# A change to a kernel

A Trainium2 kernel in raw Bass. Each change is traced through the code before it is run; then its result is given, and at the end why.

## The inputs

From the reference program:

~~~python
kernel_name = 'mk_gnn_preln_d2_gnn_r32_9eaa1b'
~~~

The reference program's inputs, by name, type and shape:

~~~text
x: float32 [50000, 128]
src: int32 [25000]
dst: int32 [25000]
edge_weight: float32 [25000]
L0_gnn_W1: float32 [257, 128]
L0_gnn_b1: float32 [128]
L0_gnn_W2: float32 [128, 128]
L0_gnn_b2: float32 [128]
L0_gnn_U1: float32 [256, 128]
L0_gnn_c1: float32 [128]
L0_gnn_U2: float32 [128, 128]
L0_gnn_c2: float32 [128]
L1_gnn_W: float32 [128, 128]
L1_gnn_bias: float32 [128]
L1_gnn_gamma: float32 [128]
L1_gnn_beta: float32 [128]
~~~

## The kernel

This version passes the check below. Parts that the changes do not touch are left out, as marked.

~~~python
from contextlib import ExitStack
import concourse.bass as bass
from concourse import mybir
F32 = mybir.dt.float32
BF16 = mybir.dt.bfloat16
# ... lines 6 to 11 stand in the diff
G = P * J
LN_EPS = 1e-5
BN_EPS = 1e-5
SLOPE = 0.01
XW = D + 3
MEAN, SCALE, DINV = D, D + 1, D + 2
RESTART = 1e30
def gnn_kernel(nc, x, src, dst, w, W1, b1, W2, b2, U1, c1, U2, c2, W, bias, gamma, beta, out):
    N = x.shape[0]
    E = src.shape[0]
    EG = -(-E // G)
    ET = EG * J
    NG = -(-N // G)
    LAST_BASE = N - G
    DOUBLE = ((NG - 1) * G - LAST_BASE) // J
    assert NG == 2 * EG and EG % 2 == 1 and ((NG - 1) * G - LAST_BASE) % J == 0
    EC = 2 * P
    EQ = EG * G // EC
    EFULL = E // EC
    EREST = E - EFULL * EC
# ... lines 32 to 37 stand in the diff
    acte_d = nc.dram_tensor("acte_d", (EG * P, G), F32, kind="Internal").ap()
    pen_d = nc.dram_tensor("pen_d", (EG, G), F32, kind="Internal").ap()
    keep_d = nc.dram_tensor("keep_d", (EG, G), F32, kind="Internal").ap()
    share_d = nc.dram_tensor("share_d", (EG, G), F32, kind="Internal").ap()
    w_d = nc.dram_tensor("w_d", (EQ, 9, EC), BF16, kind="Internal").ap()
    def rows(table, t, width):
        if isinstance(t, int):
            base = min(t * G, LAST_BASE)
            part = table[base:base + G, 0:width]
        else:
            part = table[bass.ds(t * G, G), 0:width]
        return part.rearrange("(p j) f -> p (j f)", j=J)
    def block_rows(table, t):
        return table[bass.ds(t * P, P), :] if not isinstance(t, int) else table[t * P:(t + 1) * P, :]
    def cols(t, n):
        return bass.ds(t * n, n) if not isinstance(t, int) else slice(t * n, (t + 1) * n)
    ctx = ExitStack()
    with ctx:
        def sb(name, shape, dt=F32):
            return ctx.enter_context(nc.sbuf_tensor(name, shape, dt))
        def sem(name):
            return ctx.enter_context(nc.semaphore(name))
        def sems(name, n=2):
            return [sem(f"{name}{k}") for k in range(n)]
# ... lines 62 to 70 left out
        eps_col, one_col = sb("eps_col", [P, 1]), sb("one_col", [P, 1])
        c2_row = sb("c2_row", [1, G])
# ... lines 73 to 82 left out
        hg = ring("hg", [P, G])
        hs, hd = ring("hs", [P, G]), ring("hd", [P, G], 4)
        ze, ms = ring("ze", [P, G]), ring("ms", [P, G])
        scan = ring("scan", [P, G])
        keepb = ring("keepb", [P, G], 4)
        wrow = ring("wrow", [9, G], 2, BF16)
        zr = ring("zr", [P, G])
        xe = ring("xe", [P, J * XW], 4)
        get_idx = ring("get_idx", [P, 2 * J], 4, I32)
        put_idx = ring("put_idx", [P, J], 4, I32)
        xn = ring("xn", [P, G], 8)
        hn = ring("hn", [P, G], 4)
        tn = ring("tn", [P, G])
        zn = ring("zn", [P, G], 4)
# ... lines 97 to 100 left out
        bank = [ctx.enter_context(nc.psum_tensor(f"bank{k}", [P, 512], F32)) for k in range(8)]
        any_late = sb("any_late", [1, 1], I32)
        setup_ctx = ExitStack()
        def tmp(name, shape, dt=F32):
            return setup_ctx.enter_context(nc.sbuf_tensor(name, shape, dt))
        def tmp_ring(name, shape, n=2, dt=F32):
            return [tmp(f"{name}{k}", shape, dt) for k in range(n)]
        dst_a, prev_a, next_a, src_a = (tmp(n, [P, EC], I32) for n in ("dst_a", "prev_a", "next_a", "src_a"))
        w_a = tmp("w_a", [P, EC])
        pen_a, keep_a, local_a, allkeep_a, count_a, put_a = (
            tmp(n, [P, EC]) for n in ("pen_a", "keep_a", "local_a", "allkeep_a", "count_a", "put_a"))
        srcf_a, dstf_a, same_a = tmp("srcf_a", [P, EC]), tmp("dstf_a", [P, EC]), tmp("same_a", [P, EC])
        ones_a, zeros_a = tmp("ones_a", [P, EC]), tmp("zeros_a", [P, EC])
        ends_r = tmp("ends_r", [1, 2 * EQ])
        carry_r = tmp("carry_r", [1, EQ + 1])
        carry_c = tmp("carry_c", [P, 1])
        share_a, deg_a = tmp("share_a", [P, EC]), tmp("deg_a", [P, EC])
# ... lines 118 to 123 stand in the diff
        s_edges = sem("s_edges")
        bound_i, bound_f = tmp("bound_i", [P, 1], I32), tmp("bound_f", [P, 1])
        above_a, late_a, now_a = (tmp(n, [P, EC]) for n in ("above_a", "late_a", "now_a"))
        s_bound = sem("s_bound")
        s_late = sem("s_late")
        islate_a = tmp("islate_a", [P, EC])
        lates_r, upto_r = tmp("lates_r", [1, EC]), tmp("upto_r", [1, EC])
        s_flag = sem("s_flag")
        s_split = sem("s_split")
        s_deg = sem("s_deg")
# ... lines 134 to 152 left out
        def wait(eng, signal, value):
            if not isinstance(value, int) or value > 0:
                eng.wait_ge(signal, value)
        def hold(eng, signal, value):
            if not isinstance(value, int) or value > 0:
                eng.wait_ge(signal, value)
                eng.sem_inc(s_held, 1)
        def steps(eng, n, step, first=8, last=1):
            assert first % 4 == 0 and (n - last) % 4 == 0
            for i in range(first):
                step(i, i % 4, i // 4)
            with eng.Fori(first // 4, (n - last) // 4) as h:
                for k in range(4):
                    step(4 * h + k, k, h)
            for i in range(n - last, n):
                step(i, i % 4, i // 4)
        def back(n, i, k, h):
            return i - n, (k - n) % 4, h + (k - n) // 4
        def there(i):
            return not isinstance(i, int) or 0 <= i < EG
# ... lines 173 to 176 left out
        a_get = sems("a_get", 4)
        a_gi = sem("a_gi")
        a_tr = sem("a_tr")
        a_ge = sem("a_ge")
        def gather(g, i, k, h):
            hold(g, a_tr, i - 3)
            hold(g, a_ge, i - 3)
            g.tensor_copy(get_idx[k][:, 0:J], src_t[:, cols(i, J)]).then_inc(a_gi, 1)
            g.tensor_copy(get_idx[k][:, J:2 * J], dst_t[:, cols(i, J)]).then_inc(a_gi, 1)
            hold(g, a_gi, 2 * i + 2)
            for j in range(2 * J):
                g.indirect_dma_start(
# ... lines 189 to 194 stand in the diff
                g.memset(dst_a[:, :], N).then_inc(s_blank, 1)
                g.memset(prev_a[:, :], -1).then_inc(s_blank, 1)
# ... lines 197 to 226 stand in the diff
                sp.wait_ge(s_dv, 6)
                sp.dma_start(share_d.rearrange("s (h c) -> (s h) c", c=EC), share_a[0:EQ, :]).then_inc(s_masks, 16)
                sp.wait_ge(s_weights, 16 * N_WEIGHTS)
            @block.scalar
            def _(act):
                for to, of in weight_loads:
                    act.dma_start(to, of).then_inc(s_weights, 16)
                act.wait_ge(s_arr, 12)
                nc.scalar.activation(deg_a[0:EQ, :], count_a[0:EQ, :], ACT.Sqrt, bias=one_col[0:EQ, :]).then_inc(s_deg, 1)
                act.wait_ge(s_tv, 5)
                nc.scalar.activation(dinv_t[:, :], count_t[:, :], ACT.Sqrt, bias=one_col[:, :]).then_inc(s_deg, 1)
            @block.vector
            def _(dve):
                v = nc.vector
                def indices(k, to):
                    dve.wait_ge(s_tr, k + 1)
                    v.tensor_copy(to[:, :].rearrange("p (q h) -> p h q", h=2),
                                  bank[2 + k][:, 0:2 * EQ].rearrange("p (h q) -> p h q", h=2)).then_inc(s_tv, 1)
                v.memset(ones_a[:, :], 1.0).then_inc(s_fill, 1)
                v.memset(zeros_a[:, :], 0.0).then_inc(s_fill, 1)
                v.memset(eps_col[:, :], LN_EPS).then_inc(s_fill, 1)
# ... lines 248 to 254 stand in the diff
                dve.wait_ge(s_dv, 1)
                v.tensor_scalar(pen_a[q, :], same_a[q, :], RESTART, None, ALU.mult).then_inc(s_arr, 1)
                v.tensor_scalar(keep_a[q, :], same_a[q, :], 0.0, None, ALU.is_equal).then_inc(s_arr, 1)
                dve.wait_ge(s_arr, 2)
                v.tensor_tensor_scan(local_a[q, :], keep_a[q, :], ones_a[q, :], 0.0, ALU.mult, ALU.add).then_inc(s_arr, 1)
                v.tensor_tensor_scan(allkeep_a[q, :], keep_a[q, :], zeros_a[q, :], 1.0, ALU.mult, ALU.add).then_inc(s_arr, 1)
                v.tensor_copy(srcf_a[q, :], src_a[q, :]).then_inc(s_arr, 1)
                v.tensor_copy(dstf_a[q, :], dst_a[q, :]).then_inc(s_arr, 1)
                v.tensor_copy(count_a[q, :], next_a[q, :]).then_inc(s_arr, 1)
                dve.wait_ge(s_arr, 7)
                v.tensor_tensor(same_a[q, :], count_a[q, :], dstf_a[q, :], ALU.is_equal).then_inc(s_arr, 1)
                dve.wait_ge(s_arr, 8)
                v.scalar_tensor_tensor(out=put_a[q, :], in0=same_a[q, :], scalar=float(NOWHERE), in1=dstf_a[q, :],
                                       op0=ALU.mult, op1=ALU.add).then_inc(s_arr, 1)
# ... lines 269 to 273 left out
                v.tensor_scalar(above_a[q, :], dstf_a[q, :], bound_f[q, :], float(NOWHERE),
                                ALU.is_ge, ALU.mult).then_inc(s_late, 1)
                dve.wait_ge(s_late, 2)
                dve.wait_ge(s_arr, 9)
                v.scalar_tensor_tensor(out=late_a[q, :], in0=put_a[q, :], scalar=float(NOWHERE), in1=above_a[q, :],
                                       op0=ALU.add, op1=ALU.subtract).then_inc(s_late, 1)
                v.tensor_tensor(now_a[q, :], put_a[q, :], above_a[q, :], ALU.add).then_inc(s_late, 1)
                dve.wait_ge(s_late, 4)
                v.tensor_scalar(islate_a[q, :], late_a[q, :], float(N), None, ALU.is_lt).then_inc(s_late, 1)
                dve.wait_ge(s_ends, 1)
                v.tensor_copy(ends_r[:, :], bank[0][0:1, 0:2 * EQ]).then_inc(s_arr, 1)
                dve.wait_ge(s_arr, 10)
                v.tensor_tensor_scan(carry_r[:, 1:EQ + 1], ends_r[:, EQ:2 * EQ], ends_r[:, 0:EQ], 0.0,
                                     ALU.mult, ALU.add).then_inc(s_arr, 1)
                dve.wait_ge(s_carry, 1)
                v.tensor_copy(carry_c[q, :], bank[1][q, 0:1]).then_inc(s_dv, 1)
                dve.wait_ge(s_dv, 2)
                v.scalar_tensor_tensor(out=count_a[q, :], in0=allkeep_a[q, :], scalar=carry_c[q, :], in1=local_a[q, :],
                                       op0=ALU.mult, op1=ALU.add).then_inc(s_arr, 1)
                for k, to in ((2, put_t), (3, late_t), (4, count_t)):
                    indices(k, to)
                dve.wait_ge(s_flag, 1)
                v.tensor_copy(lates_r[:, :], bank[7][0:1, 0:EC]).then_inc(s_flag, 1)
                dve.wait_ge(s_flag, 2)
                v.tensor_tensor_scan(upto_r[:, :], ones_a[0:1, :], lates_r[:, :], 0.0, ALU.mult, ALU.add).then_inc(s_flag, 1)
                dve.wait_ge(s_flag, 3)
                v.tensor_copy(any_late[:, :], upto_r[:, EC - 1:EC]).then_inc(s_flag, 1)
                dve.wait_ge(s_deg, 2)
                v.reciprocal(dinv_t[:, :], dinv_t[:, :]).then_inc(s_dv, 1)
                v.reciprocal(share_a[q, :], deg_a[q, :]).then_inc(s_dv, 1)
                dve.wait_ge(s_dv, 4)
                v.tensor_tensor(deg_a[q, :], share_a[q, :], same_a[q, :], ALU.mult).then_inc(s_dv, 1)
                dve.wait_ge(s_dv, 5)
                v.tensor_tensor(share_a[q, :], share_a[q, :], deg_a[q, :], ALU.subtract).then_inc(s_dv, 1)
                for tile in x1n:
                    v.memset(tile[:, :].rearrange("p (j a) -> p j a", a=XW)[:, :, DINV], 1.0).then_inc(s_fill, 1)
            @block.tensor
            def _(pe):
                def transposed(k, of):
                    for h in range(2):
# ... lines 314 to 319 stand in the diff
                    last = nc.tensor.matmul(bank[0][0:1, k * EQ:(k + 1) * EQ], of[0:EQ, EC - 1:EC],
                                            ident[0:EQ, 0:EQ], start=True, stop=True)
                last.then_inc(s_ends, 1)
                pe.wait_ge(s_arr, 6)
                transposed(0, srcf_a)
                transposed(1, dstf_a)
                pe.wait_ge(s_arr, 11)
                nc.tensor.matmul(bank[1][0:EQ, 0:1], carry_r[:, 0:EQ], ones_row[:, 0:1],
                                 start=True, stop=True).then_inc(s_carry, 1)
                pe.wait_ge(s_late, 4)
                transposed(2, now_a)
# ... lines 331 to 334 left out
                nc.tensor.matmul(bank[7][0:1, 0:EC], one_col[0:EQ, :], islate_a[0:EQ, :],
# ... lines 336 to 339 left out
        def late_rows(g, table, of, width, landing, signal, indexed):
            g.wait_ge(s_flag, 4)
            late = g.value_load(any_late[0:1, 0:1])
            with g.If(late > 0):
                with g.Fori(0, EG) as i:
                    g.dma_start(landing[:, :], block_rows(of, i)).then_inc(signal, 16)
                    g.tensor_copy(put_idx[0][:, :], late_t[:, cols(i, J)]).then_inc(indexed, 1)
                    hold(g, signal, 80 * i + 16)
                    hold(g, indexed, EG + i + 1)
                    for j in range(J):
                        g.indirect_dma_start(
                            out=table[:, :], in_=landing[:, j * width:(j + 1) * width],
                            out_offset=bass.IndirectOffsetOnAxis(ap=put_idx[0][:, j:j + 1], axis=0),
                            in_offset=None, bounds_check=N - 1, oob_is_err=False).then_inc(signal, 16)
                    hold(g, signal, 80 * i + 80)
        v, s, mm, tr = nc.vector, nc.scalar, nc.tensor.matmul, nc.tensor.transpose
        a_mask = sems("a_mask", 4)
        a_w = sems("a_w")
        a_put = sems("a_put", 4)
        a_lin = sems("a_lin", 4)
        a_x = sems("a_x", 8)
        a_x1 = sems("a_x1", 4)
# ... lines 362 to 379 left out
        with nc.Block() as block:
            @block.gpsimd
            def _(g):
                def scatter(i, k, h):
                    hold(g, a_put[k], 64 * h)
                    g.tensor_copy(put_idx[k][:, :], put_t[:, cols(i, J)]).then_inc(a_pi, 1)
# ... lines 386 to 389 left out
                    for j in range(J):
                        g.indirect_dma_start(
                            out=x1_d[:, :], in_=xe[k][:, j * XW:(j + 1) * XW],
                            out_offset=bass.IndirectOffsetOnAxis(ap=put_idx[k][:, j:j + 1], axis=0),
                            in_offset=None, bounds_check=N - 1, oob_is_err=False).then_inc(a_put[k], 16)
                def step(i, k, h):
                    if not isinstance(i, int) or i > 0:
                        gather(g, i, k, h)
                    if there(back(6, i, k, h)[0]):
                        scatter(*back(6, i, k, h))
# ... lines 400 to 408 left out
            def _(sp):
# ... lines 410 to 413 left out
                def step(i, k, h):
                    if not isinstance(i, int) or i > 1:
                        nodes(i, k)
                    k2 = k % 2
                    wait(sp, a_scan, i - 3)
                    sp.dma_start(keepb[k][:, :], pen_d[cols(i, 1), :].to_broadcast([P, G])).then_inc(a_mask[k], 16)
                    wait(sp, a_hid, i - 1)
                    sp.dma_start(wrow[k2][:, :], w_d[cols(i, 2), :, :].rearrange("h r c -> r h c"))\
                      .then_inc(a_w[k2], 16)
# ... lines 423 to 425 left out
                for n in range(3):
                    sp.dma_start(c2_three[n:n + 1, :], c2_parts[n][:, :]).then_inc(s_masks, 16)
                    for m in range(3):
                        sp.dma_start(w1w9[3 * m + n:3 * m + n + 1, :], w1w_parts[n][:, :]).then_inc(s_masks, 16)
                        sp.dma_start(w_d[:, 3 * n + m, :], w_parts[n][0:EQ, :]).then_inc(s_masks, 16)
# ... lines 431 to 433 left out
            def _(dve):
                q = slice(0, EQ)
                def finish(i, k, h):
# ... lines 437 to 442 left out
                    v.tensor_copy(edge_rows[:, :, DINV], dinv_t[:, cols(i, J)]).then_inc(a_fe, 1)
# ... lines 444 to 446 left out
                def add_edges(i, k, h):
# ... lines 448 to 450 left out
                    v.tensor_tensor(by_tile(xe[k], XW)[:, :, 0:D], by_tile(BX[0], D),
                                    xg[k][:, G:2 * G].rearrange("p (j a) -> p j a", a=D),
                                    ALU.add).then_inc(a_ge, 1)
                def add_nodes(i, k, h):
                    for d in range(2):
# ... lines 456 to 458 left out
                        v.tensor_tensor(by_tile(x1n[k4], XW)[:, :, 0:D], by_tile(BX[1 + d], D),
                                        by_tile(xn[2 * k + d], D), ALU.add).then_inc(a_ne, 1)
# ... lines 461 to 474 left out
                def scan_step(i, k, h):
# ... lines 476 to 479 left out
                    v.tensor_tensor_scan(
                        scan[k % 2][:, :], keepb[k][:, :], ms[k % 2][:, :],
                        -RESTART if isinstance(i, int) and i == 0 else scan[1 - k % 2][:, G - 1:G],
                        ALU.add, ALU.max).then_inc(a_scan, 1)
# ... lines 484 to 498 left out
                def normalise(i, k, h):
# ... lines 500 to 504 left out
                    v.scalar_tensor_tensor(out=nb0[k2][:, :], in0=mv0[k2][:, J:4 * J, 0], scalar=-1.0,
                                           in1=rs0[k2][:, J:4 * J], op0=ALU.mult, op1=ALU.mult).then_inc(a_nb, 1)
# ... lines 507 to 511 left out
                def step(i, k, h):
                    if there(i):
                        normalise(i, k, h)
                    if there(back(2, i, k, h)[0]):
                        add_edges(*back(2, i, k, h))
                        add_nodes(*back(2, i, k, h))
                    if there(back(1, i, k, h)[0]):
                        scan_step(*back(1, i, k, h))
                    if there(back(-1, i, k, h)[0]):
                        statistics(*back(-1, i, k, h))
                    if there(back(3, i, k, h)[0]):
                        finish(*back(3, i, k, h))
                    if there(back(-1, i, k, h)[0]):
                        moments(*back(-1, i, k, h))
                    if there(back(2, i, k, h)[0]):
                        statistics1(*back(2, i, k, h))
                v.memset(ones_bf[:, :], 1.0).then_inc(s_fill, 1)
                dve.wait_ge(s_weights, 16 * N_WEIGHTS)
                for n, (of, parts, rest) in enumerate((
# ... lines 531 to 535 left out
                    v.tensor_copy(parts[0], of).then_inc(s_split, 1)
                    dve.wait_ge(s_split, 5 * n + 1)
                    v.tensor_tensor(rest[0], of, parts[0], ALU.subtract).then_inc(s_split, 1)
# ... lines 539 to 541 left out
                    v.tensor_tensor(rest[1], rest[0], parts[1], ALU.subtract).then_inc(s_split, 1)
# ... lines 543 to 550 left out
            def _(act):
# ... lines 552 to 559 left out
                def store(i, k, h):
                    wait(act, a_fe, i + 1)
                    act.dma_start(block_rows(xe_d, i), xe[k][:, :]).then_inc(a_lin[k], 16)
# ... lines 563 to 598 left out
                def step(i, k, h):
                    k2 = k % 2
                    if there(back(1, i, k, h)[0]):
                        message_bias(*back(1, i, k, h))
                    if there(back(3, i, k, h)[0]):
                        deviations1(*back(3, i, k, h))
                    if there(i):
                        wait(act, a_nb, i + 1)
                        wait(act, a_tr, i - 1)
                        normalise(hg[k2], xg[k][:, G:2 * G], k, 0).then_inc(a_dnorm, 1)
                        node_normalise(i, k, 0)
                        wait(act, a_tr, i + 1)
                        wait(act, a_hid, i - 1)
                        s.activation(hs[k2][:, :], BT[0][:, :], ACT.Relu)
                        wait(act, a_pre, i - 3)
                        s.activation(hd[k][:, :], BT[1][:, :], ACT.Relu).then_inc(a_relu, 1)
                        node_normalise(i, k, 1)
                    if there(back(1, i, k, h)[0]):
                        node_hidden(*back(1, i, k, h)[:2], 0)
                        node_hidden(*back(1, i, k, h)[:2], 1)
                    if there(i):
                        wait(act, a_hid, i + 1)
                        wait(act, a_msg, i - 1)
                        s.activation(ze[k2][:, :], BZ[:, :], ACT.Relu, bias=b1c[:, :]).then_inc(a_ze, 1)
                    if there(i):
                        node_relu(i, k, 0)
                        node_relu(i, k, 1)
                    if there(back(-1, i, k, h)[0]):
                        deviations(*back(-1, i, k, h))
                    if there(back(1, i, k, h)[0]):
                        update_relu(*back(1, i, k, h))
                    if there(back(3, i, k, h)[0]):
                        store(*back(3, i, k, h))
# ... lines 632 to 639 left out
            def _(pe):
# ... lines 641 to 655 left out
                def pre(i, k, h):
                    wait(pe, a_scan, i + 1)
                    wait(pe, a_ze, min(i + 2, EG) if isinstance(i, int) else i + 2)
# ... lines 659 to 673 left out
                def step(i, k, h):
                    k2 = k % 2
                    if there(back(2, i, k, h)[0]):
                        update(*back(2, i, k, h))
                    if there(i):
                        wait(pe, a_norm, i + 1)
                        wait(pe, a_dnorm, i + 1)
                        wait(pe, a_ntn, 2 * i)
                        for n, tile in enumerate((xg[k], hg[k2])):
                            for j in range(J):
                                last = tr(BT[n][:, j * P:(j + 1) * P], tile[:, j * D:(j + 1) * D], ident[:, :])
                        last.then_inc(a_tr, 1)
                    if there(back(1, i, k, h)[0]):
                        for d in range(2):
                            node_pre(i - 1, d)
                    if there(i):
                        wait(pe, a_relu, i + 1)
                        wait(pe, a_w[k2], 16 * fill2(k, h) + 16)
                        wait(pe, a_zr, i - 1)
                        mm(BZ[:, :], w1w9[:, :], wrow[k2][:, :], start=True, stop=False)
                        mm(BZ[:, :], w1a[:, :], hs[k2][:, :], start=False, stop=False)
                        mm(BZ[:, :], w1b[:, :], hd[k][:, :], start=False, stop=True).then_inc(a_hid, 1)
                        node_transpose(i, k, 0)
                        node_transpose(i, k, 1)
                    if there(back(1, i, k, h)[0]):
                        pre(*back(1, i, k, h))
                    if there(i):
                        wait(pe, a_ze, i + 1)
                        wait(pe, a_nzn, 2 * i)
                        mm(BM[:, :], w2[:, :], ze[k2][:, :], start=True, stop=True).then_inc(a_msg, 1)
                steps(pe, EG, step)
                for i in range(EG, EG + 2):
                    step(i, i % 4, i // 4)
        setup_ctx.close()
# ... lines 708 to 714 stand in the diff
        b_norm, b_tr, b_relu, b_scan = (sem("b_" + n) for n in ("norm", "tr", "relu", "scan"))
        b_w = sem("b_w")
        b_wd = sem("b_wd")
        b_we = sem("b_we")
        b_act = sem("b_act")
        b_sc, b_nnorm, b_ntr, b_nrelu, b_nw, b_nb, b_nact, b_done = (
            sem("b_" + n) for n in ("sc", "nnorm", "ntr", "nrelu", "nw", "nb", "nact", "done"))
        BW, BD, BN = bank[2], bank[3:5], bank[5:7]
        with nc.Block() as block:
            @block.gpsimd
            def _(g):
                def step(i, k, h):
                    hold(g, b_tr, i - 3)
                    g.tensor_copy(get_idx[k][:, 0:J], src_t[:, cols(i, J)]).then_inc(b_gi, 1)
                    hold(g, b_gi, i + 1)
                    for j in range(J):
                        g.indirect_dma_start(
                            out=xg[k][:, j * XW:(j + 1) * XW], out_offset=None, in_=x1_d[:, :],
                            in_offset=bass.IndirectOffsetOnAxis(ap=get_idx[k][:, j:j + 1], axis=0),
                            bounds_check=N - 1, oob_is_err=False).then_inc(b_get[k], 16)
                steps(g, EG, step, 4, KEPT)
            @block.sync
            def _(sp):
                def step(i, k, h):
# ... lines 739 to 747 stand in the diff
                          .then_inc(b_x[2 * (k % 2) + d], 16)
                steps(sp, EG, step, 4, KEPT)
            @block.vector
# ... lines 751 to 757 stand in the diff
                        scan[k % 2][:, :], keepb[k][:, :], hs[k % 2][:, :],
                        0.0 if isinstance(i, int) and i == 0 else scan[1 - k % 2][:, G - 1:G],
# ... lines 760 to 766 stand in the diff
                    return v.scalar_tensor_tensor(out=to[:, :], in0=of[:, :], scalar=SLOPE, in1=of[:, :],
                                                  op0=ALU.mult, op1=ALU.max)
                def statistics(slot, part):
                    to = stats[:, slot, :] if isinstance(slot, int) else stats[:, bass.ds(slot, 1), :]
                    return v.bn_stats(to, part)
                def activation(i, k, h):
                    k2 = k % 2
                    edges = kept_tile(i, 2) or zr[k2]
                    nodes = [kept_tile(i, d) or zn[2 * k2 + d] for d in range(2)]
                    wait(dve, b_we, i + 1)
                    if not kept_tile(i, 2):
# ... lines 778 to 784 left out
                    hold(dve, b_act, i + 1)
                    statistics(i + NG, edges[:, :])
                    hold(dve, b_nact, 2 * i + 2)
                    for d in range(2):
                        part = nodes[d][:, :]
                        if isinstance(i, int) and 2 * i + d == NG - 1:
# ... lines 791 to 793 left out
                def normalise(i, k, h):
                    wait(dve, b_get[k], 64 * h + 64)
                    wait(dve, b_xe[k], 16 * h + 16)
                    for tile in (xg[k], xe[k]):
                        for j in range(J):
                            row, m = tile[:, j * XW:j * XW + D], j * XW + D
                            last = v.tensor_scalar(row, row, tile[:, m:m + 1], tile[:, m + 1:m + 2],
                                                   ALU.subtract, ALU.mult)
                    last.then_inc(b_norm, 1)
                def node_scales(i, k, h):
# ... lines 804 to 806 left out
                    for d in range(2):
                        wait(dve, b_x[2 * k2 + d], 16 * fill2(k, h) + 16)
                        v.scalar_tensor_tensor(out=rs1[k2][:, J * d:J * d + J], in0=nodes[d][:, :, DINV], scalar=1.0,
                                               in1=nodes[d][:, :, SCALE], op0=ALU.is_ge, op1=ALU.mult).then_inc(b_sc, 1)
                    wait(dve, b_sc, 4 * i + 2)
                    for d in range(2):
                        v.scalar_tensor_tensor(out=nb0[k2][:, J * d:J * d + J], in0=nodes[d][:, :, MEAN], scalar=-1.0,
                                               in1=rs1[k2][:, J * d:J * d + J], op0=ALU.mult,
                                               op1=ALU.mult).then_inc(b_sc, 1)
                def step(i, k, h):
                    if there(back(1, i, k, h)[0]):
                        scan_step(*back(1, i, k, h))
                    if there(i):
                        node_scales(i, k, h)
                    if there(back(-1, i, k, h)[0]):
                        normalise(*back(-1, i, k, h))
                    if there(back(1, i, k, h)[0]):
                        degree_step(*back(1, i, k, h))
                    if there(back(2, i, k, h)[0]):
                        activation(*back(2, i, k, h))
# ... lines 827 to 831 left out
            def _(act):
# ... lines 833 to 844 left out
                def step(i, k, h):
# ... lines 846 to 848 left out
                    if there(i):
# ... lines 850 to 853 left out
                        s.activation(hg[k2][:, :], bank[1][:, :], ACT.Relu).then_inc(b_relu, 1)
# ... lines 855 to 885 left out
            def _(pe):
# ... lines 887 to 891 left out
                def step(i, k, h):
                    if there(i):
                        wait(pe, b_norm, i + 1)
                        wait(pe, b_relu, i)
                        for n, tile in enumerate((xg[k], xe[k])):
                            for j in range(J):
                                last = tr(bank[n][:, j * P:(j + 1) * P], tile[:, j * XW:j * XW + D], ident[:, :])
                        last.then_inc(b_tr, 1)
                    if there(back(1, i, k, h)[0]):
                        times_w(*back(1, i, k, h))
                        for d in range(2):
                            wait(pe, b_nrelu, 2 * (i - 1) + d + 1)
                            wait(pe, b_nb, 2 * (i - 1) + d - 1)
                            mm(BN[d][:, :], wg[:, :], tn[d][:, :], start=True, stop=True).then_inc(b_nw, 1)
                    if there(i):
                        for d in range(2):
                            wait(pe, b_nnorm, 2 * i + d + 1)
                            wait(pe, b_nrelu, 2 * i + d - 1)
                            for j in range(J):
                                last = tr(BD[d][:, j * P:(j + 1) * P], x1n[2 * (k % 2) + d][:, j * XW:j * XW + D],
                                          ident[:, :])
                            last.then_inc(b_ntr, 1)
# ... lines 914 to 916 left out
        o_ld = [sems(f"o_ld{n}_", 4) for n in range(3)]
        o_st = sems("o_st", 4)
        o_put = sems("o_put", 4)
# ... lines 920 to 935 left out
        with nc.Block() as block:
            @block.gpsimd
            def _(g):
                def scatter(i, k, h):
                    hold(g, o_put[k], 64 * h)
                    g.tensor_copy(put_idx[k][:, :], put_t[:, cols(i, J)]).then_inc(o_pi, 1)
# ... lines 942 to 948 left out
                    for j in range(J):
                        g.indirect_dma_start(
                            out=out[:, :], in_=hn[k][:, j * D:(j + 1) * D],
                            out_offset=bass.IndirectOffsetOnAxis(ap=put_idx[k][:, j:j + 1], axis=0),
                            in_offset=None, bounds_check=N - 1, oob_is_err=False).then_inc(o_put[k], 16)
# ... lines 954 to 961 left out
            def _(sp):
                def step(i, k, h):
                    for n in range(3):
                        if not kept_tile(i, n):
                            wait(sp, o_y, 3 * (i - 4) + n + 1)
                            a = block_rows(act_d, 2 * i + n) if n < 2 else block_rows(acte_d, i)
                            sp.dma_start(oa[n][k][:, :], a).then_inc(o_ld[n][k], 16)
                        wait(sp, o_sum, 3 * (i - 4) + n + 1)
                        r = rows(x1_d, 2 * i + n, XW) if n < 2 else block_rows(xe_d, i)
                        sp.dma_start(ox[n][k][:, :], r).then_inc(o_ld[n][k], 16)
                steps(sp, EG, step, 4, KEPT)
            @block.vector
            def _(dve):
                c = {n: tile[:, :] for n, tile in small.items()}
                count = [0]
                def chained(instruction):
                    count[0] += 1
                    instruction.then_inc(o_chain, 1)
                    dve.wait_ge(o_chain, count[0])
# ... lines 981 to 998 left out
                v.tensor_tensor(c["shift"], betac[:, :], c["prod"], ALU.subtract).then_inc(o_coef, 1)
                def step(i, k, h):
                    for n in range(3):
                        wait(dve, o_tr, 3 * i + n + 1)
                        wait(dve, o_ld[n][k], loaded(i, h))
                        if n < 2:
                            k4 = 2 * (k % 2) + n
                            wait(dve, o_st[k4], 16 * fill2(k, h))
                            to = oo[k4]
                        else:
                            wait(dve, o_put[k], 64 * h)
                            to = hn[k]
                        last = v.tensor_tensor(by_tile(to, D), by_tile(bank[(3 * k + n) % 6], D),
                                               by_tile(ox[n][k], XW)[:, :, 0:D], ALU.add)
                        last.then_inc(o_sum, 1)
                steps(dve, EG, step, 4, KEPT)
            @block.scalar
            def _(act):
# ... lines 1017 to 1026 left out
                def step(i, k, h):
                    for n in range(3):
                        y = oy[n][k % 2]
                        if not kept_tile(i, n):
                            wait(act, o_ld[n][k], loaded(i, h))
                        wait(act, o_tr, 3 * (i - 2) + n + 1)
                        s.activation(y[:, :], (kept_tile(i, n) or oa[n][k])[:, :], ACT.Identity, bias=small["shift"][:, :],
                                     scale=small["scale"][:, :]).then_inc(o_y, 1)
                    if there(back(1, i, k, h)[0]):
                        store(*back(1, i, k, h))
# ... lines 1037 to 1041 left out
            def _(pe):
                def step(i, k, h):
                    for n in range(3):
                        wait(pe, o_y, 3 * i + n + 1)
                        wait(pe, o_sum, 3 * (i - 2) + n + 1)
                        for j in range(J):
                            last = tr(bank[(3 * k + n) % 6][:, j * D:(j + 1) * D],
                                      oy[n][k % 2][:, j * P:(j + 1) * P], ident[:, :])
                        last.then_inc(o_tr, 1)
# ... lines 1051 to 1068 left out
~~~

## The check

Each version is built for the chip and then run in the instruction-level simulator with its race detector on. The run must end, and the outputs must be finite and agree with the reference within bounds. A version can fail by a data race, a semaphore race, a deadlock, NaN or inf, wrong values, a read of memory that it has not written, or a refusal by the build. The simulator fills memory that was never written with NaN and refuses most reads of bytes that still belong to an earlier tile. The race detector takes semaphore waits and drains, with what follows from them, as order. Queue order serves between TensorE's matmuls and transposes, except in the row-tile case below; on another engine it does not order a compute instruction's write after an earlier compute instruction's read, whatever the distance. It also counts as data races, when nothing orders them, two engines on one PSUM bank and 32-partition quadrant, reads included; two matmuls from different row tiles of one tiling mode into one bank and quadrant; and two Pool instructions in which different Q7 cores both read or both write the same 16 partitions, the cores being counted from each operand's start partition. A wait on an engine's compute instruction covers its earlier compute instructions. Most reads of SBUF or PSUM bytes last written under another tensor's name are refused, padding included.

## Change 1, to the kernel above

~~~diff
--- before.py
+++ after.py
@@ -6,6 +6,7 @@
 I32 = mybir.dt.int32
 ALU = mybir.AluOpType
 ACT = mybir.ActivationFunctionType
+AXIS_X, AXIS_C = mybir.AxisListType.X, mybir.AxisListType.C
 P = 128
 D = 128
 J = 4
@@ -32,6 +33,12 @@
     assert EQ == EFULL + 1 and EREST > 1
     KEPT = 9
     NOWHERE = 2 * N
+    SORT_C = 28
+    SORT_W = EG * G // SORT_C
+    sorted_d = [nc.dram_tensor(n, (E, 1), dt, kind="Internal").ap()
+                for n, dt in (("src_s", I32), ("dst_s", I32), ("w_s", F32))]
+    key_d = nc.dram_tensor("key_d", (EG * G, 1), F32, kind="Internal").ap()
+    rank_d = nc.dram_tensor("rank_d", (EG * G, 1), F32, kind="Internal").ap()
     x1_d = nc.dram_tensor("x1_d", (N, XW), F32, kind="Internal").ap()
     xe_d = nc.dram_tensor("xe_d", (EG * P, J * XW), F32, kind="Internal").ap()
     act_d = nc.dram_tensor("act_d", (NG * P, G), F32, kind="Internal").ap()
@@ -118,6 +125,17 @@
         rest_row = tmp_ring("rest_row", [1, G])
         rest_a = tmp_ring("rest_a", [P, EC])
         w_parts = tmp_ring("w_part", [P, EC], 3, BF16)
+        place_i = tmp("place_i", [P, SORT_W], I32)
+        place_f, bkey, hit, hits = (tmp(n, [P, SORT_W]) for n in ("place_f", "bkey", "hit", "hits"))
+        edge_i, edge_f, key_c, rank_c = tmp("edge_i", [P, 1], I32), tmp("edge_f", [P, 1]), tmp("key_c", [P, 1]), tmp("rank_c", [P, 1])
+        rank_r, rank_i = tmp("rank_r", [1, SORT_W]), tmp("rank_i", [P, 1], I32)
+        own = [tmp(f"own{n}", [P, 1], dt) for n, dt in enumerate((I32, I32, F32))]
+        key_a, misorder_a = tmp("key_a", [P, EC]), tmp("misorder_a", [P, EC])
+        misorders_f, misorders = tmp("misorders_f", [1, 1]), tmp("misorders", [1, 1], I32)
+        s_order = sem("s_order")
+        s_seen = sem("s_seen")
+        s_sort = sem("s_sort")
+        s_sorted = sem("s_sorted")
         s_blank = sem("s_blank")
         s_fill = sem("s_fill")
         s_weights = sem("s_weights")
@@ -189,6 +207,77 @@
                     out=xg[k][:, j * D:(j + 1) * D], out_offset=None, in_=x[:, :],
                     in_offset=bass.IndirectOffsetOnAxis(ap=get_idx[k][:, j:j + 1], axis=0),
                     bounds_check=N - 1, oob_is_err=False).then_inc(a_get[k], 16)
+        def flat(v, a, b):
+            return v[a:b].rearrange("(q c) -> q c", c=EC)
+        def line(v, a, b):
+            return v[a:b].rearrange("(q c) -> q c", q=1)
+        def load_edges(eng, tile, v, signal):
+            eng.dma_start(tile[0:EFULL, :], flat(v, 0, EFULL * EC)).then_inc(signal, 16)
+            eng.dma_start(tile[EFULL:EQ, 0:EREST], line(v, EFULL * EC, E)).then_inc(signal, 16)
+        def load_before(eng, v, signal):
+            full = EFULL * EC
+            eng.dma_start(prev_a[0:1, 1:EC], line(v, 0, EC - 1)).then_inc(signal, 16)
+            eng.dma_start(prev_a[1:EFULL, :], flat(v, EC - 1, full - 1)).then_inc(signal, 16)
+            eng.dma_start(prev_a[EFULL:EQ, 0:EREST], line(v, full - 1, E - 1)).then_inc(signal, 16)
+        def sort_edges(g):
+            count = [0]
+            def step(instruction):
+                count[0] += 1
+                instruction.then_inc(s_sort, 1)
+                g.wait_ge(s_sort, count[0])
+            step(g.iota(place_i[:, :], pattern=[[1, SORT_W]], base=0, channel_multiplier=0))
+            step(g.tensor_copy(place_f[:, :], place_i[:, :]))
+            step(g.iota(edge_i[:, :], pattern=[[0, 1]], base=0, channel_multiplier=1))
+            step(g.tensor_scalar(key_a[0:EQ, :], dst_a[0:EQ, :], 2.0, None, ALU.mult))
+            g.dma_start(key_d.rearrange("(q c) o -> q (c o)", c=EC), key_a[0:EQ, :]).then_inc(s_seen, 16)
+            hold(g, s_seen, 16 * 6)
+            STEPS, DMAS = 4 + 5 * ET, 16 * (2 + ET)
+            with g.Fori(0, SORT_C) as c:
+                steps0, dmas0 = c * STEPS + count[0], c * DMAS + 16 * 6
+                chunk = key_d[bass.ds(c * SORT_W, SORT_W), :].rearrange("(q e) o -> q (e o)", q=1)
+                g.dma_start(bkey[:, :], chunk.to_broadcast([P, SORT_W])).then_inc(s_seen, 16)
+                g.memset(hits[:, :], 0.0).then_inc(s_sort, 1)
+                g.tensor_copy(edge_f[:, :], edge_i[:, :]).then_inc(s_sort, 1)
+                hold(g, s_sort, steps0 + 2)
+                with g.Fori(0, ET) as t:
+                    first = steps0 + 5 * t + 2
+                    g.dma_start(key_c[:, :], key_d[bass.ds(t * P, P), :]).then_inc(s_seen, 16)
+                    hold(g, s_seen, dmas0 + 16 * t + 32)
+                    g.tensor_scalar(hit[:, :], place_f[:, :], edge_f[:, :], key_c[:, :],
+                                    ALU.is_le, ALU.add).then_inc(s_sort, 1)
+                    hold(g, s_sort, first + 1)
+                    g.tensor_tensor(hit[:, :], hit[:, :], bkey[:, :], ALU.subtract).then_inc(s_sort, 1)
+                    hold(g, s_sort, first + 2)
+                    g.tensor_scalar(hit[:, :], hit[:, :], 0.0, None, ALU.is_le).then_inc(s_sort, 1)
+                    hold(g, s_sort, first + 3)
+                    g.tensor_tensor(hits[:, :], hits[:, :], hit[:, :], ALU.add).then_inc(s_sort, 1)
+                    g.tensor_scalar(edge_f[:, :], edge_f[:, :], float(P), None, ALU.add).then_inc(s_sort, 1)
+                    hold(g, s_sort, first + 5)
+                g.tensor_reduce(rank_r[:, :], hits[:, :], AXIS_C, ALU.add).then_inc(s_sort, 1)
+                g.tensor_scalar(place_f[:, :], place_f[:, :], float(SORT_W), None, ALU.add).then_inc(s_sort, 1)
+                hold(g, s_sort, steps0 + STEPS)
+                g.dma_start(rank_d[bass.ds(c * SORT_W, SORT_W), :].rearrange("(q e) o -> q (e o)", q=1),
+                            rank_r[:, :]).then_inc(s_seen, 16)
+                hold(g, s_seen, dmas0 + DMAS)
+            steps1, dmas1 = count[0] + SORT_C * STEPS, 16 * 6 + SORT_C * DMAS
+            def tile(t, n):
+                at = bass.ds(t * P, n) if not isinstance(t, int) else slice(t * P, t * P + n)
+                for to, of in zip(own, (src, dst, w)):
+                    g.dma_start(to[0:n, :], of[at].rearrange("(p o) -> p o", o=1)).then_inc(s_seen, 16)
+                g.dma_start(rank_c[0:n, :], rank_d[at, :]).then_inc(s_seen, 16)
+                hold(g, s_seen, dmas1 + 16 * 7 * t + 16 * 4)
+                g.tensor_copy(rank_i[0:n, :], rank_c[0:n, :]).then_inc(s_sort, 1)
+                hold(g, s_sort, steps1 + t + 1)
+                for to, of in zip(sorted_d, own):
+                    g.indirect_dma_start(
+                        out=to[:, :], in_=of[0:n, :],
+                        out_offset=bass.IndirectOffsetOnAxis(ap=rank_i[0:n, 0:1], axis=0),
+                        in_offset=None, bounds_check=E - 1, oob_is_err=False).then_inc(s_seen, 16)
+                hold(g, s_seen, dmas1 + 16 * 7 * t + 16 * 7)
+            with g.Fori(0, E // P) as t:
+                tile(t, P)
+            if E % P:
+                tile(E // P, E % P)
         with nc.Block() as block:
             @block.gpsimd
             def _(g):
@@ -197,30 +286,36 @@
                 g.memset(next_a[:, :], N).then_inc(s_blank, 1)
                 g.memset(src_a[:, :], 0).then_inc(s_blank, 1)
                 g.memset(w_a[:, :], 0.0).then_inc(s_blank, 1)
+                g.wait_ge(s_blank, 5)
+                load_edges(g, dst_a, dst, s_seen)
+                load_before(g, dst, s_seen)
                 g.iota(bound_i[:, :], pattern=[[0, 1]], base=G, channel_multiplier=G).then_inc(s_bound, 1)
                 g.memset(ident[:, :], 0.0).then_inc(s_id, 1)
                 g.wait_ge(s_id, 1)
                 g.affine_select(out=ident[:, :], in_=ident[:, :], compare_op=ALU.not_equal, fill=1.0,
                                 base=0, pattern=[[-1, P]], channel_multiplier=1).then_inc(s_id, 1)
+                g.wait_ge(s_order, 4)
+                unsorted = g.value_load(misorders[0:1, 0:1])
+                with g.If(unsorted > 0):
+                    g.wait_ge(s_edges, 48)
+                    sort_edges(g)
+                g.sem_inc(s_sorted, 1)
                 g.wait_ge(s_tv, 2)
                 gather(g, 0, 0, 0)
             @block.sync
             def _(sp):
-                def flat(v, a, b):
-                    return v[a:b].rearrange("(q c) -> q c", c=EC)
-                def line(v, a, b):
-                    return v[a:b].rearrange("(q c) -> q c", q=1)
-                sp.wait_ge(s_blank, 5)
+                by_dst = [v.rearrange("e o -> (e o)") for v in sorted_d]
                 full = EFULL * EC
-                for tile, v in ((dst_a, dst), (src_a, src), (w_a, w)):
-                    sp.dma_start(tile[0:EFULL, :], flat(v, 0, full)).then_inc(s_edges, 16)
-                    sp.dma_start(tile[EFULL:EQ, 0:EREST], line(v, full, E)).then_inc(s_edges, 16)
-                sp.dma_start(prev_a[0:1, 1:EC], line(dst, 0, EC - 1)).then_inc(s_edges, 16)
-                sp.dma_start(prev_a[1:EFULL, :], flat(dst, EC - 1, full - 1)).then_inc(s_edges, 16)
-                sp.dma_start(prev_a[EFULL:EQ, 0:EREST], line(dst, full - 1, E - 1)).then_inc(s_edges, 16)
-                sp.dma_start(next_a[0:EFULL, :], flat(dst, 1, full + 1)).then_inc(s_edges, 16)
-                sp.dma_start(next_a[EFULL:EQ, 0:EREST - 1], line(dst, full + 1, E)).then_inc(s_edges, 16)
-                sp.wait_ge(s_edges, 16 * 11)
+                for to, of in zip(by_dst, (src, dst, w)):
+                    sp.dma_start(to, of[:]).then_inc(s_edges, 16)
+                sp.wait_ge(s_edges, 48)
+                sp.wait_ge(s_sorted, 1)
+                for tile, v in zip((src_a, dst_a, w_a), by_dst):
+                    load_edges(sp, tile, v, s_edges)
+                load_before(sp, by_dst[1], s_edges)
+                sp.dma_start(next_a[0:EFULL, :], flat(by_dst[1], 1, full + 1)).then_inc(s_edges, 16)
+                sp.dma_start(next_a[EFULL:EQ, 0:EREST - 1], line(by_dst[1], full + 1, E)).then_inc(s_edges, 16)
+                sp.wait_ge(s_edges, 16 * 14)
                 sp.wait_ge(s_arr, 2)
                 sp.dma_start(pen_d.rearrange("s (h c) -> (s h) c", c=EC), pen_a[0:EQ, :]).then_inc(s_masks, 16)
                 sp.dma_start(keep_d.rearrange("s (h c) -> (s h) c", c=EC), keep_a[0:EQ, :]).then_inc(s_masks, 16)
@@ -248,7 +343,13 @@
                 v.memset(one_col[:, :], 1.0).then_inc(s_fill, 1)
                 v.memset(ones_row[:, :], 1.0).then_inc(s_fill, 1)
                 v.memset(carry_r[:, :], 0.0).then_inc(s_fill, 1)
-                dve.wait_ge(s_edges, 16 * 11)
+                dve.wait_ge(s_seen, 16 * 5)
+                v.tensor_tensor(misorder_a[0:EQ, :], prev_a[0:EQ, :], dst_a[0:EQ, :], ALU.is_gt).then_inc(s_order, 1)
+                dve.wait_ge(s_order, 2)
+                v.tensor_reduce(misorders_f[:, :], bank[7][0:1, 0:EC], AXIS_X, ALU.add).then_inc(s_order, 1)
+                dve.wait_ge(s_order, 3)
+                v.tensor_copy(misorders[:, :], misorders_f[:, :]).then_inc(s_order, 1)
+                dve.wait_ge(s_edges, 16 * 14)
                 dve.wait_ge(s_fill, 6)
                 q = slice(0, EQ)
                 v.tensor_tensor(same_a[q, :], prev_a[q, :], dst_a[q, :], ALU.subtract).then_inc(s_dv, 1)
@@ -314,6 +415,10 @@
                         last = nc.tensor.transpose(bank[2 + k][:, h * EQ:(h + 1) * EQ],
                                                    of[0:EQ, h * P:(h + 1) * P], ident[0:EQ, 0:EQ])
                     last.then_inc(s_tr, 1)
+                pe.wait_ge(s_fill, 6)
+                pe.wait_ge(s_order, 1)
+                nc.tensor.matmul(bank[7][0:1, 0:EC], one_col[0:EQ, :], misorder_a[0:EQ, :],
+                                 start=True, stop=True).then_inc(s_order, 1)
                 pe.wait_ge(s_id, 2)
                 pe.wait_ge(s_arr, 4)
                 for k, of in enumerate((local_a, allkeep_a)):
@@ -708,7 +813,7 @@
         kept = [[sb(f"kept{n}_{i}", [P, G]) for n in range(3)] for i in range(KEPT)]
         def kept_tile(i, n):
             return kept[i - (EG - KEPT)][n] if isinstance(i, int) and EG - KEPT <= i < EG else None
-        b_get, b_keep, b_share, b_xe = (sems("b_" + n, 4) for n in ("get", "keep", "share", "xe"))
+        b_get, b_mask, b_xe = (sems("b_" + n, 4) for n in ("get", "mask", "xe"))
         b_x = sems("b_x", 4)
         b_ae, b_an = sems("b_ae"), sems("b_an", 4)
         b_gi = sem("b_gi")
@@ -739,9 +844,9 @@
                     wait(sp, b_tr, i - 3)
                     sp.dma_start(xe[k][:, :], block_rows(xe_d, i)).then_inc(b_xe[k], 16)
                     wait(sp, b_scan, i - 3)
-                    sp.dma_start(keepb[k][:, :], keep_d[cols(i, 1), :].to_broadcast([P, G])).then_inc(b_keep[k], 16)
+                    sp.dma_start(keepb[k][:, :], keep_d[cols(i, 1), :].to_broadcast([P, G])).then_inc(b_mask[k], 16)
                     wait(sp, b_wd, i - 3)
-                    sp.dma_start(hd[k][:, :], share_d[cols(i, 1), :].to_broadcast([P, G])).then_inc(b_share[k], 16)
+                    sp.dma_start(hd[k][:, :], share_d[cols(i, 1), :].to_broadcast([P, G])).then_inc(b_mask[k], 16)
                     for d in range(2):
                         wait(sp, b_ntr, 2 * i + d - 3)
                         sp.dma_start(x1n[2 * (k % 2) + d][:, :], rows(x1_d, 2 * i + d, XW))\
@@ -751,7 +856,7 @@
             def _(dve):
                 def scan_step(i, k, h):
                     wait(dve, b_relu, i + 1)
-                    wait(dve, b_keep[k], 16 * h + 16)
+                    wait(dve, b_mask[k], 32 * h + 32)
                     wait(dve, b_w, i - 1)
                     wait(dve, b_scan, i)
                     v.tensor_tensor_scan(
@@ -760,7 +865,7 @@
                         ALU.mult, ALU.add).then_inc(b_scan, 1)
                 def degree_step(i, k, h):
                     wait(dve, b_w, i + 1)
-                    wait(dve, b_share[k], 16 * h + 16)
+                    wait(dve, b_mask[k], 32 * h + 32)
                     wait(dve, b_we, i - 1)
                     v.tensor_tensor(ze[k % 2][:, :], BW[:, :], hd[k][:, :], ALU.mult).then_inc(b_wd, 1)
                 def leaky(to, of):
~~~

### Trace

1. Hunks in order.
- AXIS_X and AXIS_C names.
- SORT_C = 28, SORT_W, DRAM `sorted_d` (three), `key_d`, `rank_d`.
- Setup tiles `place_i` to `misorders`; semaphores s_order, s_seen, s_sort, s_sorted.
- `flat`, `line`, `load_edges`, `load_before`, `sort_edges`.
- Pool: early load of `dst_a` and `prev_a`, the value load, the `If`, an s_sorted increment.
- SP: copies to `sorted_d`, then 11 loads from there; target 16 * 14.
- DVE: misorder compare, reduce of bank 7, copy.
- PE: matmul into bank 7.
- Phase b: b_keep[4] and b_share[4] become b_mask[4]; waits become `32 * h + 32`.

2. Sizes. The asserts fit E = 25000 and N = 50000: EG = 49, ET = 196, EQ = 98, EFULL = 97, EREST = 168. SORT_W is then 25088 / 28 = 896 exactly. Setup grows by six rows of 3584 bytes and two of 1024, about 23.6 KB plus columns. Allocation lines are left out, so no total can be formed. The printed setup tiles come to about 33 KB before and 57 KB after, while the `kept` tiles that follow `setup_ctx.close()` take 27 * 2048 = 55296 bytes plus whatever else that phase allocates. No overflow is shown. Semaphores: four added, eight replaced by four, so the net is zero.

3. First Pool part. Five memsets on s_blank, then `g.wait_ge(s_blank, 5)`, then two DMAs into `dst_a` and three into `prev_a`, making s_seen 80. Does a DMA race a memset? The wait closes that. Element `prev_a[0, 0]` stays -1, pad entries of `prev_a` are -1 and of `dst_a` N, so every byte in rows 0 to 97 has a writer.

4. DVE `dve.wait_ge(s_seen, 16 * 5)`: can another increment meet it? The only later ones are in `sort_edges`, after s_order 4, which follows this wait. `is_gt` takes int32 inputs that start in partition 0 and writes fp32 `misorder_a[0:98]`. Values to 50000 are exact in fp32, under the 2^24 limit.

5. PE waits `s_fill` 6. The six memsets are ones_a, zeros_a, eps_col, one_col, ones_row, carry_r, all before the DVE's s_seen wait, so one_col is written. s_order 1 covers `misorder_a`. The matmul has K = 98, M = 1, N = 256 fp32 (1 KiB, one bank) and start=True, and brings s_order to 2. DVE waits 2, reduces along the free axis from PSUM, reaches 3, waits 3, copies to int32, reaches 4. Four increments in one chain: no ambiguity.

6. Does the later `bank[7]` matmul with `islate_a` collide with the reduce? PE waits `s_late` 4 before it. DVE waited s_order 3 earlier in its stream, so the reduce is finished by then. Ordered.

7. Pool `g.wait_ge(s_order, 4)` and then the value load of `misorders[0:1, 0:1]`: written int32, complete. Cycle check: Pool needs DVE and PE through s_order. They need s_seen and s_fill, issued before Pool's wait. SP needs s_sorted, DVE then needs s_edges 224, Pool then needs s_tv 2. PE's `s_id` 2 is raised before Pool's wait. No loop.

8. SP. Three DRAM-to-DRAM copies of 25000 elements, same dtype, no cast on HWDGE; s_edges 48. SP waits for 48 and for s_sorted before reading `sorted_d`. Loads: 2 + 2 + 2 + 3 + 2 = 11, plus 3 = 14, matching 224. `zip((src_a, dst_a, w_a), by_dst)` follows the order src, dst, w. The slices `1, full + 1` and `full + 1, E` stay in range.

9. The removed SP wait on s_blank: who orders the memsets of `src_a`, `next_a` and `w_a` before these DMAs? Pool waits s_blank 5 before its `sem_inc(s_sorted, 1)`, a sequencer instruction after that wait, so the order carries. The increment must not vouch for engine work in flight: everything it needs (s_blank, s_order, the sort's last hold) was waited for, so the skill's warning about trailing increments does not bite. Rewriting `dst_a` and `prev_a` follows the DVE read through s_order.

10. Is the branch taken? The earlier version's restart logic on neighbouring equal `dst` only serves grouped edges, and it passes, so a sorted draw is most likely. The branch is checked anyway.

11. `sort_edges`. Prologue: four steps, each waited; `key_d` filled with 98 * 256 = 25088 values; s_seen 96. Trip c: steps 2 + 5 * 196 + 2 = 984 = STEPS; DMAs 1 + 196 + 1 = 198. At t = 0 the wait is dmas0 + 32, the broadcast and `key_c`. At t = 98 it is dmas0 + 1600, 100 DMAs. At t = 195 the last step wait is steps0 + 975 + 2 + 5 = steps0 + 982, then reduce and place add give 984. `hit`, `edge_f` and `key_c` are rewritten only after holds. `bkey` and `hits` are rewritten after the trip's last holds.

12. Meaning: `[place <= e] + key_e - key_p <= 0` with key 2 * dst counts smaller dst, and equal dst at an earlier index: a stable rank. Pads have key 2N and land at ranks from 25000. Both pointer scalars are fp32. The partition-axis reduce is on Pool, where the skill places it, and touches SBUF only.

13. `tile`: 195 trips of 128 and one of 40. Four loads (64), rank copy, three scatters (112 per trip). Indices are unique. `g.wait_ge(s_edges, 48)` orders scatters after SP's copies; SP reads wait for s_sorted. The final s_seen exceeds 100000. That matters at run time only in the branch, though the last integer waits are built always.

14. b_mask. Slot k receives keepb and hd, 32 per fill. `scan_step(i)` waits 32h + 32: can a later fill stand in for an unlanded hd(i)? keepb(i + 4) is issued after `b_scan` reaches i + 1, which is scan_step(i), which itself needed both. So no. For i = 0, h = 0: 32. For i = 20, h = 5: 192, and fill 6 starts only after that scan. For i = 48, k = 0, h = 12: 416 = 13 fills. The skill's hazard of two DMAs in flight sharing a semaphore is avoided because only the full sum is waited for.

15. Does the stronger scan wait deadlock? hd(i) needs `b_wd` i - 3, that is degree_step(i - 4), and DVE runs degree_step(i - 4) three steps before it reaches scan_step(i - 1). SP issues keepb then hd, needing nothing from scan(i). degree_step(i) repeats a value the DVE has already seen. Closed.

16. Weighing. No fault stands outside the branch. The riskiest new access is the SP reload of `dst_a` and `prev_a` over bytes the DVE and Pool read, closed by `sp.wait_ge(s_sorted, 1)` behind `g.wait_ge(s_order, 4)`. What remains open is the space total and builder limits on the sort's operands and wait values. The forecast is a pass.

Verdict before the run: it passes the check (chance of passing: 77 in 100).

### Result

The version passed the check.

## Why change 1 passed

A near version failed with a semaphore race:

~~~text
SemaphoreRace: DVE (I-318) waits for semaphore $101 s_seen >= 80, which can be met by Pool (I-58) (incremented it to 16), Pool (I-59) (incremented it to 32), Pool (I-60) (incremented it to 48), Pool (I-61) (incremented it to 64), Pool (I-62) (incremented it to 80) and also by Pool (I-60) (incremented it to 48), Pool (I-61) (incremented it to 64), Pool (I-62) (incremented it to 80), Pool (I-69) (incremented it to 96), Pool (I-70) (incremented it to 112): on hardware the wait may pass after either.
~~~

From that version to this one (the hunks that bear on the fault; 5 others are left out):

~~~diff
--- before.py
+++ after.py
@@ -295,10 +295,8 @@
                 g.affine_select(out=ident[:, :], in_=ident[:, :], compare_op=ALU.not_equal, fill=1.0,
                                 base=0, pattern=[[-1, P]], channel_multiplier=1).then_inc(s_id, 1)
-                for to, of in zip(sorted_d, (src, dst, w)):
-                    g.dma_start(to.rearrange("e o -> (e o)"), of[:]).then_inc(s_seen, 16)
-                g.wait_ge(s_seen, 16 * 8)
                 g.wait_ge(s_order, 4)
                 unsorted = g.value_load(misorders[0:1, 0:1])
                 with g.If(unsorted > 0):
+                    g.wait_ge(s_edges, 48)
                     sort_edges(g)
                 g.sem_inc(s_sorted, 1)
@@ -309,4 +307,7 @@
                 by_dst = [v.rearrange("e o -> (e o)") for v in sorted_d]
                 full = EFULL * EC
+                for to, of in zip(by_dst, (src, dst, w)):
+                    sp.dma_start(to, of[:]).then_inc(s_edges, 16)
+                sp.wait_ge(s_edges, 48)
                 sp.wait_ge(s_sorted, 1)
                 for tile, v in zip((src_a, dst_a, w_a), by_dst):
~~~

The easiest place to break is DVE's `dve.wait_ge(s_seen, 16 * 5)`. It must mean that the five Pool loads into `dst_a` and `prev_a` have landed, so every other `s_seen` increment must be ordered after that wait or after the increments of those five loads.

The near version issued three copies into `sorted_d` on `s_seen` from Pool, before `g.wait_ge(s_order, 4)`. Its message says that 80 can be met by I-58 to I-62, or by I-60, I-61, I-62, I-69 and I-70. By their counts, 16 to 80 and then 96 and 112, I-58 to I-62 are the five loads and I-69 and I-70 are the first two copies, so the wait could pass with two loads missing. That rule comes from the message. The DMA page of the Trainium skill gives the same hazard for DMAs in flight that share a semaphore.

Here the copies run on SP with `then_inc(s_edges, 16)`. The remaining `s_seen` increments are in `sort_edges`, behind `g.wait_ge(s_order, 4)`, and `s_order` reaches 4 only after DVE has passed its wait.

`s_edges` stays clear too: `sp.wait_ge(s_edges, 48)` and `sp.wait_ge(s_sorted, 1)` precede the 11 loads, so Pool's wait for 48 can be met by the three copies alone. DVE and SP wait for the full 16 * 14 = 224.

On a chip. No chip run of this version is shown, and a pass in the simulator leaves that open.

The trace in hindsight. The forecast was right. Step 4 decided it: it asked whether another increment could meet the wait for 80 and closed it with `s_order` 4, the line that the near version's run bears out.

Step 16 named the SP reload as the riskiest access rather than this semaphore. Step 10 rests on a guess that the draw is sorted. Step 2 formed no space total, because allocation lines are left out.

The pass settles that the build accepts the sort's operands, the wait values and the space. It does not show that the `If` branch ran, so the sort's results and the large `s_seen` counts of step 13 remain not run as far as printed.

To carry over. When a new early load gets a partial-count wait on a DMA semaphore, check that every other DMA counting on that semaphore is issued after something that itself follows the wait, or after the DMAs that the wait counts have landed; otherwise give those DMAs another semaphore.
